# A change to a kernel

A Trainium2 kernel in Tile for eight cores. Each change is traced through the code before it is run; then its result is given, and at the end why.

## The inputs

From the reference program:

~~~python
kernel_name = 'mk_conv_seq_d1_conv_nchw64_aabca4'
~~~

The reference program's inputs, by name, type and shape, before any split over the cores:

~~~text
x: bfloat16 [2, 64, 96, 96]
L0_conv_n1_g: bfloat16 [64]
L0_conv_n1_b: bfloat16 [64]
L0_conv_w3: bfloat16 [64, 1, 3, 3]
L0_conv_b3: bfloat16 [64]
L0_conv_w5: bfloat16 [64, 1, 5, 5]
L0_conv_b5: bfloat16 [64]
L0_conv_w7: bfloat16 [64, 1, 7, 7]
L0_conv_b7: bfloat16 [64]
L0_conv_gate_w: bfloat16 [64, 64]
L0_conv_gate_b: bfloat16 [64]
L0_conv_proj_w: bfloat16 [64, 64]
L0_conv_proj_b: bfloat16 [64]
L0_conv_n2_g: bfloat16 [64]
L0_conv_n2_b: bfloat16 [64]
L0_conv_q_w: bfloat16 [64, 64]
L0_conv_q_b: bfloat16 [64]
L0_conv_k_w: bfloat16 [64, 64]
L0_conv_k_b: bfloat16 [64]
L0_conv_v_w: bfloat16 [64, 64]
L0_conv_v_b: bfloat16 [64]
~~~

## The kernel

This version passes the check below.

~~~python
import numpy as np
import concourse.bass as bass
import concourse.tile as tile
from concourse import mybir
from concourse.kernels.custom_comms.mesh import tile_mesh_allgather_device
from concourse.libnrt import PhysicalAddress, get_dma_mask_from_physical
from concourse.masks import make_identity
from concourse.replica_groups import logical_to_physical_core_id
FP = mybir.dt.float32
BF = mybir.dt.bfloat16
ACT = mybir.ActivationFunctionType
ALU = mybir.AluOpType
POOL = mybir.EngineType.Pool
SP = mybir.EngineType.SP
EPS = 1e-5
SHIFT = 0.8
L_MIN, L_LO, L_HI = 1e-30, 1e-26, 1e34
NT = 2304
NK = 9216
ONES2 = float(np.array([0x3F803F80], np.uint32).view(np.float32)[0])
def input_shard_spec():
    ch = (("core_b", "hbm"), None, None, None)
    return {"x": ("core_a", ("core_b", "hbm"), None, None), "L0_conv_w3": ch, "L0_conv_w5": ch, "L0_conv_w7": ch}
def _ranks(arm):
    r = arm.logical % 8
    base = arm.logical - r
    phys = [logical_to_physical_core_id(base + t, arm.node_id_4) for t in range(8)]
    pas = [PhysicalAddress.from_phys(p) for p in phys]
    masks = [get_dma_mask_from_physical(int(arm) % 128, p) for p in phys]
    return r, pas, masks
class _InOrder:
    def __init__(self, tc, eng):
        self._tc, self._eng = tc, eng
    def __getattr__(self, name):
        call = getattr(self._eng, name)
        def ordered(*args, **kwargs):
            return self._tc.keep_in_program_order(call(*args, **kwargs))
        return ordered
def kernel(tc, ins, outs):
    nc = tc.nc
    out = outs[0]
    ve, se, ge, te, sy = (_InOrder(tc, e) for e in (nc.vector, nc.scalar, nc.gpsimd, nc.tensor, nc.sync))
    P = {k.replace("L0_conv_", ""): v for k, v in ins.items()}
    x = P["x"]
    with tc.tile_pool(name="const", bufs=1) as cp, tc.tile_pool(name="work", bufs=2) as wp, \
            tc.tile_pool(name="pp", bufs=3) as pp, \
            tc.tile_pool(name="ps", bufs=1, space=bass.MemoryType.PSUM) as ps:
        def s_tile():
            return ps.tile([128, 1536], FP, name="s", bufs=2)
        def misc(shape, dt=FP):
            return ps.tile(shape, dt, name="misc", bufs=1)
        def lane(shape, dt=FP):
            return ps.tile(shape, dt, name="acc", bufs=1)
        KT = cp.tile([128, NK], BF, name="KT")
        ST = cp.tile([128, 4, 2, 4], FP, name="ST")
        FA = cp.tile([1, 8, 1], FP, name="FA")
        ST1 = cp.tile([128, 4, 2], FP, name="ST1")
        F = [cp.tile([128, 4, 117 if k == 0 else 96], BF, name=f"F{k}") for k in range(3)]
        XR = cp.tile([128, 12, 96], BF, name="XR")
        R = cp.tile([128, 4, NT], BF, name="R")
        with tc.collective(replica_groups=[list(range(8))], shared_outs=[KT[:], ST[:], R[:], FA[:], ST1[:], XR[:]] + [f[:] for f in F], sems=14) as cc:
            WRM = cp.tile([128, 512], BF, name="WRM")
            ve.memset(WRM[:].bitcast(FP), 0.0)
            H = cp.tile([128, 15, 102], BF, name="H")
            ve.memset(H[:, 0:1, :].bitcast(FP), 0.0)
            ve.memset(H[:, 12:13, :].bitcast(FP), 0.0)
            ve.memset(H[:, 1:12, 0:3], 0.0)
            ve.memset(H[:, 1:12, 99:102], 0.0)
            W7 = cp.tile([16, 49], BF, name="W7")
            W5 = cp.tile([16, 25], BF, name="W5")
            W3 = cp.tile([16, 9], BF, name="W3")
            MB = cp.tile([64, 5, 64], BF, name="MB")
            sy.dma_start(out=W7[:], in_=P["w7"].rearrange("c o a b -> c (o a b)"))
            sy.dma_start(out=W5[:], in_=P["w5"].rearrange("c o a b -> c (o a b)"))
            sy.dma_start(out=W3[:], in_=P["w3"].rearrange("c o a b -> c (o a b)"))
            def load_rows(eng, r):
                lo = 5 + r if r < 3 else r - 3
                k = 1 if r < 3 else 0
                eng.dma_start(out=H[16 * r:16 * r + 16, k:k + 12, 3:99],
                              in_=x[0].rearrange("c (k r) w -> r c k w", r=8)[lo, :, :, :])
            VN = ["n1_g", "n1_b", "b3", "b5", "b7", "gate_b", "proj_b", "n2_g", "n2_b", "q_b", "v_b"]
            VR = cp.tile([len(VN), 128], BF, name="VR")
            def load_vector(eng, j):
                eng.dma_start(out=VR[j:j + 1, 0:64], in_=P[VN[j]].rearrange("(o c) -> o c", o=1))
            for r in range(4):
                load_rows(sy, r)
            for j, n in ((0, "gate_w"), (1, "proj_w")):
                sy.dma_start(out=MB[0:64, j, :], in_=P[n][:, :])
            for j in range(5, len(VN)):
                load_vector(sy, j)
            for j, n in ((2, "q_w"), (3, "k_w"), (4, "v_w")):
                sy.dma_start(out=MB[0:64, j, :], in_=P[n][:, :])
            for r in range(4, 8):
                load_rows(ge, r)
            ident = cp.tile([128, 128], BF, name="ident")
            make_identity(nc, ident[:])
            WP = cp.tile([16, 23, 7], BF, name="WP")
            ve.memset(WP[:], 0.0)
            SEL = cp.tile([16, 1152], BF, name="SEL")
            ve.memset(SEL[:].bitcast(FP), 0.0)
            ep = cp.tile([128, 2], FP, name="ep")
            ve.memset(ep[:, 0:1], 0.0)
            ve.memset(ep[:, 1:2], EPS)
            nhalf = cp.tile([128, 1], FP, name="nhalf")
            ve.memset(nhalf[:], -0.5)
            DM = cp.tile([128, 1], FP, name="DM")
            se.activation(DM[:], nhalf[:], ACT.Tanh)
            one = cp.tile([128, 2], FP, name="one")
            ve.memset(one[:, 0:1], ONES2)
            ve.memset(one[:, 1:2], 0.0)
            Q = cp.tile([128, NT], BF, name="Q")
            se.copy(Q[64:128, :].bitcast(FP), one[64:128, 1:2].to_broadcast([64, NT // 2]))
            se.copy(KT[64:128, :].bitcast(FP), one[64:128, 0:1].to_broadcast([64, NK // 2]))
            ve.tensor_copy(SEL[:].rearrange("c (r d) -> c r d", r=8)[:, :, 0:16], ident[0:16, 0:16].rearrange("c (u d) -> c u d", u=1).to_broadcast([16, 8, 16]))
            I16 = cp.tile([128, 16], BF, name="I16")
            with nc.allow_low_precision("one term is not zero"):
                ve.tensor_reduce(out=I16[:], in_=ident[:].rearrange("p (r d) -> p d r", r=8), axis=mybir.AxisListType.X, op=ALU.add)
            def warm(n, bank=lane):
                w = bank([128, 512])
                for _ in range(n):
                    te.matmul(w[:], WRM[:, 0:128], WRM[:], start=True, stop=True)
            warm(7)
            MK = cp.tile([128, 4, 13], BF, name="MK")
            ve.memset(MK[:], 0.0)
            ve.memset(MK[:, 0:3, 3:10], 1.0)
            ve.memset(MK[0:48, 0, 3:10], 0.0)
            ve.memset(MK[0:48, 3, 3:10], 1.0)
            BD = cp.tile([128, 2, 128], BF, name="BD")
            ve.memset(BD[:], 0.0)
            on1 = cp.tile([128, 128], FP, name="on1")
            ve.memset(on1[:], 1326.0 / (64 * 9216))
            on2 = cp.tile([128, 128], FP, name="on2")
            ve.memset(on2[:], 1.0 / (512 * 1152))
            EPV = cp.tile([128, 32], FP, name="EPV")
            ve.memset(EPV[:], 0.0)
            ve.memset(EPV[:, 4:5], EPS * 512 * 1152 / 128)
            GY = cp.tile([128, 128], BF, name="GY")
            ve.memset(GY[:].bitcast(FP), 0.0)
            QA = cp.tile([128, 768], BF, name="QA")
            ve.memset(QA[64:128, :].bitcast(FP), 0.0)
            cs = cp.tile([128, 128], BF, name="cs")
            ve.memset(cs[:].bitcast(FP), 0.0)
            WVA = cp.tile([128, 128], BF, name="WVA")
            ve.memset(WVA[:].bitcast(FP), 0.0)
            LM = cp.tile([128, 390], BF, name="LM")
            ge.memset(LM[:].bitcast(FP), 0.0)
            ge.memset(LM[0:1, 64:390:65], L_MIN)
            on5 = cp.tile([128, 128], BF, name="on5")
            ge.memset(on5[:], 1.0)
            on4 = cp.tile([128, 1], FP, name="on4")
            ve.memset(on4[:], 1.0)
            on3 = cp.tile([64, 1], BF, name="on3")
            ve.memset(on3[:], 1.0)
            w7v = WP[:, 7:14, :]
            ve.tensor_copy(w7v, W7[:].rearrange("p (a b) -> p a b", a=7))
            ve.tensor_tensor(out=w7v[:, 1:6, 1:6], in0=w7v[:, 1:6, 1:6], in1=W5[:].rearrange("p (a b) -> p a b", a=5), op=ALU.add)
            ve.tensor_tensor(out=w7v[:, 2:5, 2:5], in0=w7v[:, 2:5, 2:5], in1=W3[:].rearrange("p (a b) -> p a b", a=3), op=ALU.add)
            wx = misc([128, 16, 7])
            for r in range(8):
                te.matmul(wx[:], SEL[:, 128 * r:128 * r + 128], WP[:, r:r + 16, :], start=(r == 0), stop=(r == 7))
            warm(4)
            WX = cp.tile([128, 2, 7, 8], FP, name="WX")
            for j in range(2):
                ve.tensor_copy(WX[:, j, :, :], wx[:, 8 * j:8 * j + 8, :].rearrange("p e d -> p d e"))
            D = [cp.tile([128, 7, 128], BF, name=f"D{j}") for j in range(2)]
            def taps(eng, j, a, b):
                n = (b - a) * 8
                eng.tensor_tensor(
                    out=D[j][:, a:b, :].rearrange("p d (e c) -> p (d e) c", c=16),
                    in0=I16[:].rearrange("p (u c) -> p u c", u=1).to_broadcast([128, n, 16]),
                    in1=WX[:, j, a:b, :].rearrange("p d (e u) -> p (d e) u", u=1).to_broadcast([128, n, 16]),
                    op=ALU.mult)
            taps(ve, 0, 0, 3)
            taps(ge, 1, 4, 7)
            for j in range(5):
                load_vector(ge, j)
            taps(ve, 0, 3, 7)
            taps(ve, 1, 0, 4)
            def rstd(tot, tag):
                m = cp.tile([128, 8], FP, name="m" + tag)
                if len(tot.shape) > 2:
                    ve.tensor_reduce(out=m[:, 0:2], in_=tot, axis=mybir.AxisListType.XY, op=ALU.add)
                else:
                    ve.tensor_tensor(out=m[:, 0:2], in0=tot, in1=ep[:], op=ALU.add)
                ve.scalar_tensor_tensor(out=m[:, 3:4], in0=m[:, 0:1], scalar=m[:, 0:1], in1=m[:, 1:2], op0=ALU.mult, op1=ALU.subtract, reverse1=True)
                ge.tensor_tensor(out=m[:, 4:5], in0=m[:, 3:4], in1=nhalf[:], op=ALU.pow)
                return m
            def affine(m, g, b):
                ve.tensor_tensor(out=m[:, 5:6], in0=g, in1=m[:, 4:5], op=ALU.mult)
                ve.tensor_tensor(out=m[:, 6:7], in0=m[:, 0:1], in1=m[:, 5:6], op=ALU.mult)
                ve.tensor_tensor(out=m[:, 7:8], in0=b, in1=m[:, 6:7], op=ALU.subtract)
            GP = [s_tile(), s_tile()]
            CV = [GP[0][:, 0:384], GP[1][:, 0:384]]
            Hk = H[:].rearrange("p (t k) w -> p t k w", k=3)
            def conv(k, j, dxs=range(7)):
                cv = CV[k].rearrange("p (t w) -> p t w", w=96)
                i = k + j
                for dx in dxs:
                    te.matmul(cv, D[j][:, dx, :], Hk[:, i // 3:i // 3 + 4, i % 3, dx:dx + 96], start=(j == 0 and dx == 0), stop=(j == 1 and dx == 6))
            def drain(k):
                se.copy(FS[k][:, :, 0:96], CV[k].rearrange("p (t w) -> p t w", w=96))
            FS = [cp.tile([128, 4, 117 if k == 0 else 96], BF, name=f"FS{k}") for k in range(3)]
            def peers4(arm):
                r, pas, masks = _ranks(arm)
                g0 = r - r % 4
                def dst(ap, t, sem):
                    return bass.Dst(ap, rid=pas[t].rid, pnc=pas[t].pnc, write_sem=cc.sems[sem].sem)
                return r % 4, [(d, g0 + (r + d) % 4) for d in (1, 2, 3)], [g0 + t for t in range(4)], dst
            def exchange(k):
                for arm in tc.SwitchCoreId([POOL], n=256):
                    q, _, team, dst = peers4(arm)
                    pieces = []
                    for e in range(8):
                        pr, t2_ = divmod(7 - e, 2)
                        for t in range(4):
                            pieces.append(([FS[k][16 * e:16 * e + 16, t, :]], [dst(F[k][64 * t2_ + 16 * q:64 * t2_ + 16 * q + 16, pr, :], team[t], 10 + k)]))
                    cc.remote_dma_fused([bass.RemoteDMATransfer(dma_engine_mask=0xFFFF, pieces=pieces)])
            for arm in tc.SwitchCoreId([POOL], n=256):
                q, _, team, dst = peers4(arm)
                pieces = []
                for u in range(24):
                    for t in range(4):
                        k, r = divmod(24 * t + u + 3, 8)
                        h = 64 * (u % 2) + 16 * q
                        pieces.append(([H[16 * r:16 * r + 16, k, 3:99]], [dst(XR[h:h + 16, u // 2, :], team[t], 13)]))
                cc.remote_dma_fused([bass.RemoteDMATransfer(dma_engine_mask=0xFFFF, pieces=pieces)])
            conv(0, 0)
            bs = cp.tile([128, 3, 6], FP, name="bs")
            hf = H[:, 0:13, :].rearrange("p k w -> p (k w)")
            for b in range(3):
                ve.bn_stats(out=bs[:, b, :], in_=hf[:, 442 * b:442 * b + 442])
            mv = ST1[:, 0, :]
            ve.bn_aggr(out=mv, in_=bs[:])
            ve.scalar_tensor_tensor(out=mv[:, 1:2], in0=mv[:, 0:1], scalar=mv[:, 0:1], in1=mv[:, 1:2], op0=ALU.mult, op1=ALU.add)
            for arm in tc.SwitchCoreId([POOL], n=256):
                _, others, _, dst = peers4(arm)
                cc.remote_dma_fused([bass.RemoteDMATransfer(dma_engine_mask=0xFFFF, srcs=[mv], dsts=[dst(ST1[:, d, :], t, 9) for d, t in others])])
            smp = misc([128, 3, 7])
            for j in range(2):
                for dx in range(7):
                    te.matmul(smp[:], D[j][:, dx, :], MK[:, j:j + 3, dx:dx + 7], start=(j == 0 and dx == 0), stop=(j == 1 and dx == 6))
            fm = FS[0][:, :, 96:117].rearrange("p t (k w) -> p t k w", k=3)
            for k in range(3):
                se.copy(fm[:, :, k, :], smp[:, 1:2, :].to_broadcast([128, 4, 7]))
            se.copy(fm[:, 0, 0, :], smp[:, 0, :])
            se.copy(fm[:, 3, 2, :], smp[:, 2, :])
            conv(0, 1)
            drain(0)
            exchange(0)
            conv(1, 0)
            cc.wait_inc(cc.sems[9], 48, acquire=[ST1[:, 1:4, :]])
            ve.tensor_copy(VR[:, 64:128], VR[:, 0:64])
            s1 = cp.tile([128, 2], FP, name="s1")
            ve.tensor_reduce(out=s1[:], in_=ST1[:].rearrange("p d f -> p f d"), axis=mybir.AxisListType.X, op=ALU.add)
            tp = lane([64, 2, 64], BF)
            te.transpose(tp[:, 0, :], MB[:, 0, :], ident[0:64, 0:64])
            te.transpose(tp[:, 1, :], MB[:, 1, :], ident[0:64, 0:64])
            vt = misc([128, 16])
            t1, vp = vt[:, 0:2], vt[:, 8:14].bitcast(BF)[:, 0:len(VN)]
            te.transpose(vp, VR[:], ident[0:len(VN), 0:len(VN)])
            te.matmul(t1, on1[:], s1[:], start=True, stop=True)
            conv(1, 1)
            cv2 = lane([128, 384])
            CV.append(cv2[:])
            conv(2, 0)
            VB = cp.tile([128, len(VN)], BF, name="VB")
            ve.tensor_copy(VB[:], vp)
            V = cp.tile([128, len(VN)], FP, name="V")
            ve.tensor_copy(V[:], VB[:])
            vec = {n: V[:, j:j + 1] for j, n in enumerate(VN)}
            bf = {n: VB[0:64, j:j + 1] for j, n in enumerate(VN)}
            m1 = rstd(t1, "1")
            cb = cp.tile([128, 1], FP, name="cb")
            ve.tensor_tensor(out=cb[:], in0=vec["b3"], in1=vec["b5"], op=ALU.add)
            ve.tensor_tensor(out=cb[:], in0=cb[:], in1=vec["b7"], op=ALU.add)
            affine(m1, vec["n1_g"], vec["n1_b"])
            A1, B1 = m1[:, 5:6], m1[:, 7:8]
            for t in range(2):
                h = slice(64 * t, 64 * t + 64)
                se.copy(BD[h, 0, h], tp[:, 0, :])
                se.mul(BD[h, 1, h], tp[:, 1, :], 0.5)
            drain(1)
            exchange(1)
            hgb = cp.tile([128, 1], FP, name="hgb")
            ve.tensor_scalar(out=hgb[:], in0=vec["gate_b"], scalar1=0.5, scalar2=None, op0=ALU.mult)
            GB = cp.tile([64, 64], BF, name="GB")
            kb = cp.tile([64, 1], FP, name="kb")
            gq = cp.tile([64, 3], FP, name="gq")
            CH = [(0, 4), (4, 4), (8, 2), (10, 2)]
            X2 = cp.tile([128, 1152], BF, name="X2")
            bs2 = ST[:, 0, :, :]
            JK = cp.tile([128, 384], BF, name="JK")
            fb = [cp.tile([128, 384], BF, name=f"fb{k}") for k in range(4)]
            fg = [cp.tile([128, 384], BF, name=f"fg{k}") for k in range(4)]
            th = [cp.tile([128, 384], BF, name=f"th{k}") for k in range(4)]
            ownv = KT[0:64, 0:NT].rearrange("p (i s w) -> p s i w", s=2, w=96)
            SB = cp.tile([128, 4, 3, 7], FP, name="SB")
            SX = cp.tile([128, 8, 96], FP, name="SX")
            def conv_bias():
                ve.tensor_scalar(out=SB[:].rearrange("p i k w -> p i (k w)"), in0=F[0][:, :, 96:117], scalar1=B1, scalar2=cb[:], op0=ALU.mult, op1=ALU.add)
            def expand(k):
                e = SX[:, 4 * k - 4:4 * k, :]
                se.copy(e[:, :, 3:93], SB[:, :, k, 3:4].to_broadcast([128, 4, 90]))
                se.copy(e[:, :, 0:3], SB[:, :, k, 0:3])
                se.copy(e[:, :, 93:96], SB[:, :, k, 4:7])
            def conv_out(k):
                i0, n = CH[k]
                f = F[i0 // 4][:, i0 % 4:i0 % 4 + n, 0:96]
                o = fb[k][:, 0:96 * n].rearrange("p (i w) -> p i w", w=96)
                if k:
                    ve.scalar_tensor_tensor(out=o, in0=f, scalar=A1, in1=SX[:, i0 - 4:i0 - 4 + n, :], op0=ALU.mult, op1=ALU.add)
                    return
                sb = SB[:, :, 0, :]
                ve.scalar_tensor_tensor(out=o[:, :, 3:93], in0=f[:, :, 3:93], scalar=A1, in1=sb[:, :, 3:4].to_broadcast([128, n, 90]), op0=ALU.mult, op1=ALU.add)
                ve.scalar_tensor_tensor(out=o[:, :, 0:3], in0=f[:, :, 0:3], scalar=A1, in1=sb[:, :, 0:3], op0=ALU.mult, op1=ALU.add)
                ve.scalar_tensor_tensor(out=o[:, :, 93:96], in0=f[:, :, 93:96], scalar=A1, in1=sb[:, :, 4:7], op0=ALU.mult, op1=ALU.add)
            def gate(k):
                w = 96 * CH[k][1]
                y = GB_[k]
                te.matmul(y, BD[:, 0, :], fb[k][:, 0:w], start=True, stop=True)
                se.activation(th[k][:, 0:w], y, ACT.Tanh, bias=hgb[:], scale=0.5)
            def gated(k):
                w = 96 * CH[k][1]
                ve.tensor_tensor(out=fg[k][:, 0:w], in0=th[k][:, 0:w], in1=fb[k][:, 0:w], op=ALU.mult)
            def proj(k):
                i0, n = CH[k]
                w = 96 * n
                y = PB_[k]
                te.matmul(y, BD[:, 1, :], fb[k][:, 0:w], start=True, stop=False)
                te.matmul(y, BD[:, 1, :], fg[k][:, 0:w], start=False, stop=True)
            def residual(k):
                i0, n = CH[k]
                w = 96 * n
                y = PB_[k]
                xo = X2[:, 96 * i0:96 * (i0 + n)]
                ve.scalar_tensor_tensor(out=xo, in0=y, scalar=vec["proj_b"], in1=XR[:, i0:i0 + n, :].rearrange("p i w -> p (i w)"), op0=ALU.add, op1=ALU.add, accum_out=bs2[:, 0, k:k + 1])
            def stats(k):
                i0, n = CH[k]
                se.activation(JK[:, 0:96 * n], X2[:, 96 * i0:96 * (i0 + n)], ACT.Square, accum_out=bs2[:, 1, k:k + 1])
            def own(k):
                i0, n = CH[k]
                for s in range(2):
                    (se.copy if k == 3 else ge.tensor_copy)(ownv[:, s, i0:i0 + n, :], X2[64 * s:64 * s + 64, 96 * i0:96 * (i0 + n)].rearrange("p (i w) -> p i w", w=96))
            GB_ = [GP[0][:, 512:896], GP[1][:, 512:896]]
            PB_ = [GP[0][:, 1024:1408], GP[1][:, 1024:1408]]
            def arrived(k):
                cc.wait_inc(cc.sems[10 + k], 64, acquire=[F[k][:]])
            arrived(0)
            conv_bias()
            conv_out(0)
            WVT = cp.tile([64, 128], BF, name="WVT")
            wm = misc([64, 256])
            tv, gp = wm[:, 0:32].bitcast(BF), wm[:, 64:128]
            te.transpose(tv, MB[0:64, 4, :], ident[0:64, 0:64])
            te.matmul(gp, MB[0:64, 2, :], MB[0:64, 3, :], start=True, stop=True)
            expand(1)
            expand(2)
            conv(2, 1, range(3))
            gate(0)
            conv(2, 1, range(3, 7))
            arrived(1)
            conv_out(1)
            drain(2)
            exchange(2)
            gate(1)
            ve.tensor_copy(WVT[:, 0:64], tv)
            ve.tensor_copy(WVT[:, 64:128], tv)
            ve.tensor_copy(GB[:], gp)
            ve.tensor_scalar(out=GY[0:64, 0:64], in0=gp, scalar1=vec["n2_g"][0:64], scalar2=None, op0=ALU.mult)
            gated(0)
            proj(0)
            cc.wait_inc(cc.sems[13], 64, acquire=[XR[:]])
            residual(0)
            stats(0)
            gated(1)
            g2, p2 = misc([128, 192]), lane([128, 192])
            GB_ += [g2[:], GP[0][:, 0:192]]
            PB_ += [p2[:], GP[1][:, 0:192]]
            arrived(2)
            conv_out(2)
            proj(1)
            gate(2)
            conv_out(3)
            gate(3)
            own(0)
            residual(1)
            gated(2)
            gated(3)
            stats(1)
            own(1)
            VT = cp.tile([128, 72, 66], BF, name="VT")
            def transpose_values(b, j0=0, j1=9, t=None, copy=ve.tensor_copy):
                t = misc([128, 9, 66], BF) if t is None else t
                for j in range(j0, j1):
                    te.transpose(t[:, j, :], KT[0:66, (9 * b + j) * 128:(9 * b + j + 1) * 128], ident[0:66, 0:66])
                copy(VT[:, 9 * b + j0:9 * b + j1, :], t[:, j0:j1, :])
            GRP = [(0, 768), (768, 768), (1536, 512), (2048, 256)]
            proj(2)
            residual(2)
            stats(2)
            proj(3)
            residual(3)
            stats(3)
            wu = misc([64, 4])
            up, kp = wu[:, 0:2], wu[:, 2:3]
            te.matmul(kp, MB[0:64, 3, :], bf["q_b"], start=True, stop=True)
            te.matmul(up[:, 0:1], GB[:], bf["n2_b"], start=True, stop=True)
            te.matmul(up[:, 1:2], GY[0:64, 0:64], on3[:], start=True, stop=True)
            own(2)
            own(3)
            q0 = s_tile()
            yv = q0[:, 0:768]
            for a, n in ((0, 512), (512, 256)):
                te.matmul(yv[:, a:a + n], GY[:], KT[:, a:a + n], start=True, stop=True)
            ve.tensor_scalar(out=gq[:, 0:1], in0=vec["n2_g"][0:64], scalar1=0.125, scalar2=None, op0=ALU.mult)
            ve.tensor_copy(kb[:], kp)
            ve.scalar_tensor_tensor(out=gq[:, 1:2], in0=up[:, 0:1], scalar=kb[:], in1=gq[:, 0:1], op0=ALU.add, op1=ALU.mult)
            ve.tensor_tensor(out=gq[:, 2:3], in0=up[:, 1:2], in1=gq[:, 0:1], op=ALU.mult)
            for arm in tc.SwitchCoreId([POOL], n=256):
                r, pas, masks = _ranks(arm)
                g0 = r - r % 4
                peers = [(d, g0 + (r + d) % 4) for d in (1, 2, 3)]
                def dst(ap, t, sem):
                    return bass.Dst(ap, rid=pas[t].rid, pnc=pas[t].pnc, write_sem=sem.sem)
                cc.remote_dma_fused([bass.RemoteDMATransfer(
                    dma_engine_mask=0xFFFF, srcs=[bs2],
                    dsts=[dst(ST[:, d, :, :], t, cc.sems[0]) for d, t in peers])])
                for s in range(2):
                    cc.remote_dma_fused([bass.RemoteDMATransfer(
                        dma_engine_mask=0xFFFF, srcs=[X2[64 * s:64 * s + 64, :]],
                        dsts=[dst(KT[0:64, NT * d + 1152 * s:NT * d + 1152 * s + 1152], t, cc.sems[d]) for d, t in peers])])
            cc.wait_inc(cc.sems[0], 48, acquire=[ST[:, 1:4, :, :]])
            for d in (1, 2, 3):
                cc.wait_inc(cc.sems[d], 32, acquire=[KT[0:64, NT * d:NT * d + NT]])
            warm(4)
            t2 = lane([128, 4, 2, 4])
            te.matmul(t2[:].rearrange("p d f k -> p (d f k)"), on2[:], EPV[:], start=True, stop=False)
            te.matmul(t2[:].rearrange("p d f k -> p (d f k)"), on2[:], ST[:].rearrange("p d f k -> p (d f k)"), start=False, stop=True)
            m2 = rstd(t2[:].rearrange("p d f k -> p f d k"), "2")
            transpose_values(0, t=q0[:, 1024:1321].bitcast(BF).rearrange("p (j f) -> p j f", j=9), copy=se.copy)
            ya = misc([128, 256])
            te.matmul(ya[:], GY[:], KT[:, 0:256], start=True, stop=True)
            h64 = slice(0, 64)
            sA = cp.tile([64, 6], FP, name="sA")
            ve.reciprocal(sA[:, 4:5], m2[h64, 3:4])
            ve.tensor_tensor(out=sA[:, 0:1], in0=gq[:, 0:1], in1=sA[:, 4:5], op=ALU.mult)
            ve.scalar_tensor_tensor(out=sA[:, 5:6], in0=m2[h64, 0:1], scalar=sA[:, 4:5], in1=gq[:, 2:3], op0=ALU.mult, op1=ALU.mult)
            ve.scalar_tensor_tensor(out=sA[:, 1:2], in0=gq[:, 1:2], scalar=m2[h64, 4:5], in1=sA[:, 5:6], op0=ALU.mult, op1=ALU.subtract)
            ve.scalar_tensor_tensor(out=cs[0:64, 64:65], in0=m2[h64, 3:4], scalar=-SHIFT, in1=m2[h64, 4:5], op0=ALU.mult, op1=ALU.mult)
            mp, sf = [], []
            def first_q(k):
                a, b = 256 * k, 256 * k + 256
                ve.tensor_scalar(out=Q[0:64, a:b], in0=yv[0:64, a:b], scalar1=sA[:, 0:1], scalar2=sA[:, 1:2], op0=ALU.mult, op1=ALU.add)
            def first_shift(k):
                a, b = 256 * k, 256 * k + 256
                if k == 0:
                    se.activation(QA[0:64, a:b], ya[0:64, :], ACT.Abs, bias=sA[:, 1:2], scale=sA[:, 0:1])
                elif k == 1:
                    se.activation(QA[0:64, a:b], Q[0:64, a:b], ACT.Abs)
                else:
                    ve.scalar_tensor_tensor(out=QA[0:64, a:b], in0=Q[0:64, a:b], scalar=-1.0, in1=Q[0:64, a:b], op0=ALU.mult, op1=ALU.max)
                mp.append((misc if k == 1 else lane)([128, 256]))
                te.matmul(mp[k][:], cs[:], QA[:, a:b], start=True, stop=True)
            def first_row(k):
                (ve.tensor_copy if k else se.copy)(Q[64:65, 256 * k:256 * k + 256], mp[k][64:65])
            def bank(g, shape, dt=FP):
                return (lane if g % 2 == 0 else misc)(shape, dt)
            def queries(g, lo, n):
                qa = QA[:, 256 * (lo // 256 % 2):]
                def first():
                    y = bank(g + 1, [128, n])
                    te.matmul(y[:], GY[:], KT[:, lo:lo + n], start=True, stop=True)
                    ve.tensor_scalar(out=Q[0:64, lo:lo + n], in0=y[0:64, :], scalar1=sA[:, 0:1], scalar2=sA[:, 1:2], op0=ALU.mult, op1=ALU.add)
                    ve.scalar_tensor_tensor(out=qa[0:64, 0:n], in0=Q[0:64, lo:lo + n], scalar=-1.0, in1=Q[0:64, lo:lo + n], op0=ALU.mult, op1=ALU.max)
                def second():
                    mm = bank(g + 1, [128, n])
                    te.matmul(mm[:], cs[:], qa[:, 0:n], start=True, stop=True)
                    ve.tensor_copy(Q[64:65, lo:lo + n], mm[64:65, :])
                return [first, second]
            def value_weights():
                affine(m2, vec["n2_g"], vec["n2_b"])
                ve.tensor_copy(B2b[:], m2[h64, 7:8])
                for t in range(2):
                    h = slice(64 * t, 64 * t + 64)
                    ve.tensor_scalar(out=WVA[h, h], in0=WVT[:, 0:64], scalar1=m2[h64, 5:6], scalar2=None, op0=ALU.mult)
                bp = misc([128, 1])
                te.matmul(bp[:], WVT[:], B2b[:], start=True, stop=True)
                ve.tensor_tensor(out=bv[:], in0=bp[:], in1=vec["v_b"], op=ALU.add)
            B2b = cp.tile([64, 1], BF, name="B2b")
            bv = cp.tile([128, 1], FP, name="bv")
            LT = cp.tile([128, 18], FP, name="LT")
            steps = [(g, i) for g, (lo, n) in enumerate(GRP) for i in range(72 * n // 1536)]
            Pt, accs, done = {}, {}, {}
            POW = [3, 4, 2, 2]
            PZ = cp.tile([128, sum(POW), 128], BF, name="PZ")
            EU = cp.tile([128, 1], FP, name="EU")
            ge.memset(EU[:], float(np.e))
            def width(z):
                g, i = steps[z]
                return 1536 - (128 * POW[g] if z + 1 == len(steps) or steps[z + 1][0] != g else 0)
            def power(u, z):
                g = next(g for g in range(4) if u < sum(POW[:g + 1]))
                lo, n = GRP[g]
                c = lo + n - 128 * (sum(POW[:g + 1]) - u)
                y = bank(steps[z][0] + 1, [128, 128])
                te.matmul(y[:], KT[:, 71 * 128:72 * 128], Q[:, c:c + 128], start=True, stop=True)
                zs = wp.tile([128, 128], FP, name="zs")
                ve.tensor_copy(zs[:], y[:])
                ge.tensor_tensor(out=PZ[:, u, :], in0=EU[:].to_broadcast([128, 128]), in1=zs[:], op=ALU.pow)
            def first_scores():
                p = pp.tile([128, 1536], BF, name="p")
                s0 = s_tile()
                def busy(n):
                    for _ in range(n):
                        te.matmul(s0[:, 1024:1536], WRM[:, 0:128], WRM[:], start=True, stop=True)
                busy(3)
                for job, k in ((first_q, 0), (first_shift, 0), (first_q, 1), (first_row, 0), (first_shift, 1), (first_q, 2), (first_shift, 2), (first_row, 1), (first_row, 2)):
                    job(k)
                    if job == first_shift and k == 0:
                        busy(1)
                    if job == first_row:
                        s = (lambda: s0, lambda: misc([128, 512]), lambda: lane([128, 512]))[k]()
                        for jj in range(2):
                            te.matmul(s[:, 256 * jj:256 * jj + 256], KT[:, jj * 128:jj * 128 + 128], Q[:, 256 * k:256 * k + 256], start=True, stop=True)
                        sf.append(s)
                for k in range(3):
                    se.activation(p[:, 512 * k:512 * k + 512], sf[k][:, 0:512], ACT.Exp)
                Pt[0] = p
            def scores(z):
                g, i = steps[z]
                lo, n = GRP[g]
                s = s_tile()
                W = width(z)
                for jj in range(1536 // n):
                    blk = i * (1536 // n) + jj
                    a, b = jj * n, min((jj + 1) * n, W)
                    cuts = sorted({a, max(a, b)} | {c for c in (512, 1024) if a < c < b})
                    for a, b in zip(cuts, cuts[1:]):
                        te.matmul(s[:, a:b], KT[:, blk * 128:(blk + 1) * 128], Q[:, lo + a - jj * n:lo + b - jj * n], start=True, stop=True)
                p = pp.tile([128, 1536], BF, name="p")
                w = 768 if z == len(steps) - 1 else W
                for a in range(0, W, w):
                    b = min(a + w, W)
                    se.activation(p[:, a:b], s[:, a:b], ACT.Exp)
                Pt[z] = p
            def values(z):
                g, i = steps[z]
                lo, n = GRP[g]
                if i == 0:
                    accs[g] = bank(g, [128, n // 128, 65])
                    te.matmul(accs[g][:].rearrange("p t f -> p (t f)"), on5[:], LM[:, 0:65 * (n // 128)], start=True, stop=False, skip_group_check=True)
                p = Pt.pop(z)
                for jj in range(1536 // n):
                    blk = i * (1536 // n) + jj
                    for t in range(n // 128):
                        c = jj * n + t * 128 if z else 512 * (t // 2) + 256 * jj + 128 * (t % 2)
                        w = p[:, c:c + 128] if c < width(z) else PZ[:, sum(POW[:g + 1]) - (1536 - c) // 128, :]
                        te.matmul(accs[g][:, t, :], w, VT[:, blk, 0:65],
                                         start=False, stop=(blk == 71), skip_group_check=True)
            def normalise(g):
                lo, n = GRP[g]
                acc, T = accs[g], n // 128
                l = LT[:, lo // 128:lo // 128 + T]
                rl = wp.tile([128, 6], FP, name="rl")
                ve.reciprocal(rl[:, 0:T], acc[:, :, 64])
                o = wp.tile([128, 6, 64], BF, name="o")
                ve.tensor_tensor(out=o[:, 0:T, :], in0=acc[:, :, 0:64], in1=rl[:, 0:T].rearrange("p (t u) -> p t u", u=1).to_broadcast([128, T, 64]), op=ALU.mult)
                ve.tensor_copy(l, acc[:, :, 64])
                done[g] = o
            def project(g):
                lo, n = GRP[g]
                U = n // 256
                os_ = wp.tile([128, 384], BF, name="os")
                def turn(u0, u1):
                    ot = bank(g, [128, U, 128], BF)
                    for u in range(u0, u1):
                        te.transpose(ot[:, u, :], done[g][:, 2 * u:2 * u + 2, :].rearrange("p t f -> p (t f)"), ident[:])
                    ve.tensor_copy(os_[:, 128 * u0:128 * u1], ot[:, u0:u1, :].rearrange("p u f -> p (u f)"))
                def part():
                    pv = bank(g, [128, 128 * U])
                    te.matmul(pv[:], WVA[:], os_[:, 0:128 * U], start=True, stop=True)
                    for t in range(2):
                        h = slice(64 * t, 64 * t + 64)
                        r, x2 = (a[0:64, lo:lo + n].rearrange("c (u t f) -> t c u f", t=2, f=128)[t] for a in (R[:, 0, :], KT))
                        ve.scalar_tensor_tensor(out=r, in0=pv[h, :].rearrange("p (u f) -> p u f", f=128), scalar=bv[h, :], in1=x2, op0=ALU.add, op1=ALU.add)
                return [lambda u=u: turn(u, u + 1) for u in range(U)] + [part, lambda: send(g)]
            def send(g):
                lo, n = GRP[g]
                sl = slice(lo, lo + n)
                for arm in tc.SwitchCoreId([POOL, SP], n=256):
                    r, pas, masks = _ranks(arm)
                    if r == 0:
                        cc.wait_inc(cc.sems[4 + g], sum(16 if pas[t].phys // 4 == pas[0].phys // 4 else 8 for t in range(1, 8)), acquire=[R[:, :, sl]])
                        nc.sync.dma_start(out=out.rearrange("b c (q r) w -> (b c) q (r w)", q=4)[:, :, sl], in_=R[:, :, sl])
                    else:
                        cc.remote_dma_fused([bass.RemoteDMATransfer(
                            dma_engine_mask=masks[0], srcs=[R[0:64, 0, sl]],
                            dsts=[bass.Dst(R[64 * (r // 4):64 * (r // 4) + 64, r % 4, sl], rid=pas[0].rid, pnc=pas[0].pnc, write_sem=cc.sems[4 + g].sem)])])
            side = {}
            first = [z for z, (g, i) in enumerate(steps) if i == 0] + [len(steps)]
            def at(z, jobs, d=2):
                for k, job in enumerate(jobs):
                    side.setdefault(z + d * k, []).append(job)
            z = 0
            for b in range(1, 8):
                at(z, [lambda b=b: transpose_values(b, 0, 5), lambda b=b: transpose_values(b, 5, 9)])
                z += 4 if b < 3 else 3
            at(z, [value_weights])
            for k in range(4):
                at(z + 1 + 2 * k, queries(0, 768 + 192 * k, 192), 1)
            for k in range(2):
                at(first[1] + 18 + 4 * k, queries(1, 1536 + 256 * k, 256))
            at(first[1] + 27, queries(1, 2048, 256))
            for u in range(sum(POW)):
                z = 1 + 28 * u // 3
                at(z, [lambda u=u, z=z: power(u, z)])
            first_scores()
            scores(1)
            for z, (g, i) in enumerate(steps):
                if z + 2 < len(steps):
                    scores(z + 2)
                for job in side.get(z, []):
                    job()
                values(z)
                if z + 1 == len(steps):
                    normalise(g)
                    for job in project(g):
                        job()
                elif steps[z + 1][0] != g:
                    normalise(g)
                    at(z + 3, project(g), 2 if g < 2 else 1)
            GL = cp.tile([128, 18], FP, name="GL")
            gn = cp.tile([128, 1], FP, name="gn")
            ve.tensor_scalar(out=GL[:], in0=LT[:], scalar1=L_LO, scalar2=None, op0=ALU.is_ge)
            ve.scalar_tensor_tensor(out=GL[:], in0=LT[:], scalar=L_HI, in1=GL[:], op0=ALU.is_le, op1=ALU.mult, accum_out=gn[:])
            gc = lane([1, 1])
            te.matmul(gc[:], gn[:], on4[:], start=True, stop=True)
            FL = cp.tile([1, 1], FP, name="FL")
            ve.tensor_copy(FL[:], gc[:])
            cc.remote_dma_broadcast_einops(FA[:], FL[:], remote_sem=cc.sems[8], repeat="R p f -> S p R f")
            cc.wait_inc(cc.sems[8], 16, acquire=[FA[:]])
            fs = cp.tile([1, 1], FP, name="fs")
            ve.tensor_reduce(out=fs[:], in_=FA[:].rearrange("p r f -> p (r f)"), axis=mybir.AxisListType.X, op=ALU.add)
            BAD = cp.tile([1, 1], mybir.dt.int32, name="BAD")
            ve.tensor_scalar(out=BAD[:], in0=fs[:], scalar1=8.0 * NT, scalar2=None, op0=ALU.is_lt)
        bad = nc.values_load(BAD[0:1, 0:1], min_val=0, max_val=1)
        with tc.If(bad > 0, preferred_fallthrough_block=False):
            OT = cp.tile([64, NT], BF, name="OT")
            FR = cp.tile([64, 8, NT], BF, name="FR")
            with tc.For_i(0, NT, 128) as lo:
                q = wp.tile([128, 128], BF, name="fq")
                nc.vector.tensor_copy(q[:], Q[:, bass.ds(lo, 128)])
                mx = wp.tile([128, 8], FP, name="mx")
                nc.vector.memset(mx[:, 6:7], -3e38)
                with tc.For_i(0, NK, 1536) as k0:
                    s = s_tile()
                    for b in range(0, 1536, 512):
                        nc.tensor.matmul(s[:, b:b + 512], q[0:64, :], KT[0:64, bass.ds(k0 + b, 512)], start=True, stop=True)
                    nc.vector.tensor_reduce(out=mx[:, 0:1], in_=s[:], axis=mybir.AxisListType.X, op=ALU.max)
                    nc.vector.tensor_tensor(out=mx[:, 6:7], in0=mx[:, 6:7], in1=mx[:, 0:1], op=ALU.max)
                nm = wp.tile([128, 1], BF, name="nm")
                nc.vector.tensor_scalar(out=nm[:], in0=mx[:, 6:7], scalar1=-1.0, scalar2=None, op0=ALU.mult)
                mr = misc([128, 128])
                nc.tensor.matmul(mr[64:65, :], nm[:], ident[:], start=True, stop=True)
                nc.vector.tensor_copy(q[64:65, :], mr[64:65, :])
                sm = wp.tile([128, 65], FP, name="sm")
                nc.vector.memset(sm[:], 0.0)
                with tc.For_i(0, 72, 6) as b0:
                    s = s_tile()
                    for j in range(6):
                        nc.tensor.matmul(s[:, 128 * j:128 * j + 128], KT[:, bass.ds(b0 * 128 + 128 * j, 128)], q[:], start=True, stop=True)
                    p = pp.tile([128, 1536], BF, name="p")
                    nc.scalar.activation(p[:, 0:768], s[:, 0:768], ACT.Exp)
                    acc = lane([128, 65])
                    for j in range(6):
                        nc.tensor.matmul(acc[:], p[:, 128 * j:128 * j + 128], VT[:, bass.ds(b0 + j, 1), 0:65].rearrange("p o f -> p (o f)"), start=(j == 0), stop=(j == 5))
                    nc.vector.tensor_tensor(out=sm[:], in0=sm[:], in1=acc[:], op=ALU.add)
                nc.vector.reciprocal(mx[:, 7:8], sm[:, 64:65])
                o = wp.tile([128, 64], BF, name="fo")
                nc.vector.tensor_scalar(out=o[:], in0=sm[:, 0:64], scalar1=mx[:, 7:8], scalar2=None, op0=ALU.mult)
                ot = misc([64, 128], BF)
                nc.tensor.transpose(ot[:], o[:], ident[:])
                os_ = wp.tile([64, 128], BF, name="fs")
                nc.vector.tensor_copy(os_[:], ot[:])
                pv = misc([64, 128])
                nc.tensor.matmul(pv[:], WVA[0:64, 0:64], os_[:], start=True, stop=True)
                nc.vector.scalar_tensor_tensor(out=OT[:, bass.ds(lo, 128)], in0=pv[:], scalar=bv[0:64, :], in1=KT[0:64, bass.ds(lo, 128)], op0=ALU.add, op1=ALU.add)
            tile_mesh_allgather_device(tc, FR[:], OT[:], "R p f -> S p R f", replica_groups=[list(range(8))])
            for b in range(2):
                nc.sync.dma_start(out=out[b].rearrange("c (q r) w -> c q (r w)", q=4), in_=FR[:, 4 * b:4 * b + 4, :])
~~~

## The check

Each version is built for the chip and then run in the instruction-level simulator with its race detector on. The run must end, and the outputs must be finite and agree with the reference within bounds. A version can fail by a data race, a semaphore race, a deadlock, NaN or inf, wrong values, a read of memory that it has not written, or a refusal by the build. The simulator fills memory that was never written with NaN and refuses most reads of bytes that still belong to an earlier tile. Tile gives a tile its slot at its first write; tiles of one tag take their slots in the order in which the code first writes them, while other ready work may be reordered; a deadlock over slots is found when the kernel is built.

## Change 1, to the kernel above

~~~diff
--- before.py
+++ after.py
@@ -491,22 +491,23 @@
             LT = cp.tile([128, 18], FP, name="LT")
             steps = [(g, i) for g, (lo, n) in enumerate(GRP) for i in range(72 * n // 1536)]
             Pt, accs, done = {}, {}, {}
-            POW = [3, 4, 2, 2]
-            PZ = cp.tile([128, sum(POW), 128], BF, name="PZ")
+            POW = [3, 4, 0, 4]
+            PZ = [cp.tile([128, 128 * max(u, 1)], BF, name=f"PZ{g}") for g, u in enumerate(POW)]
             EU = cp.tile([128, 1], FP, name="EU")
             ge.memset(EU[:], float(np.e))
             def width(z):
                 g, i = steps[z]
                 return 1536 - (128 * POW[g] if z + 1 == len(steps) or steps[z + 1][0] != g else 0)
-            def power(u, z):
-                g = next(g for g in range(4) if u < sum(POW[:g + 1]))
+            def power(g, z):
                 lo, n = GRP[g]
-                c = lo + n - 128 * (sum(POW[:g + 1]) - u)
-                y = bank(steps[z][0] + 1, [128, 128])
-                te.matmul(y[:], KT[:, 71 * 128:72 * 128], Q[:, c:c + 128], start=True, stop=True)
-                zs = wp.tile([128, 128], FP, name="zs")
-                ve.tensor_copy(zs[:], y[:])
-                ge.tensor_tensor(out=PZ[:, u, :], in0=EU[:].to_broadcast([128, 128]), in1=zs[:], op=ALU.pow)
+                w = 128 * POW[g]
+                y = bank(steps[z][0] + 1, [128, w])
+                for a in range(0, w, n):
+                    b = min(a + n, w)
+                    te.matmul(y[:, a:b], KT[:, (71 - (w - 1) // n + a // n) * 128:(72 - (w - 1) // n + a // n) * 128], Q[:, lo + n - (b - a):lo + n], start=True, stop=True)
+                zs = wp.tile([128, 512], FP, name="zs")
+                ve.tensor_copy(zs[:, 0:w], y[:])
+                ge.tensor_tensor(out=PZ[g][:], in0=EU[:].to_broadcast([128, w]), in1=zs[:, 0:w], op=ALU.pow)
             def first_scores():
                 p = pp.tile([128, 1536], BF, name="p")
                 s0 = s_tile()
@@ -554,7 +555,7 @@
                     blk = i * (1536 // n) + jj
                     for t in range(n // 128):
                         c = jj * n + t * 128 if z else 512 * (t // 2) + 256 * jj + 128 * (t % 2)
-                        w = p[:, c:c + 128] if c < width(z) else PZ[:, sum(POW[:g + 1]) - (1536 - c) // 128, :]
+                        w = p[:, c:c + 128] if c < width(z) else PZ[g][:, c - width(z):c - width(z) + 128]
                         te.matmul(accs[g][:, t, :], w, VT[:, blk, 0:65],
                                          start=False, stop=(blk == 71), skip_group_check=True)
             def normalise(g):
@@ -606,14 +607,13 @@
                 at(z, [lambda b=b: transpose_values(b, 0, 5), lambda b=b: transpose_values(b, 5, 9)])
                 z += 4 if b < 3 else 3
             at(z, [value_weights])
-            for k in range(4):
-                at(z + 1 + 2 * k, queries(0, 768 + 192 * k, 192), 1)
+            for k, (a, b) in enumerate([(3, 5), (7, 9), (12, 15), (18, 21)]):
+                at(a, queries(0, 768 + 192 * k, 192), b - a)
             for k in range(2):
                 at(first[1] + 18 + 4 * k, queries(1, 1536 + 256 * k, 256))
             at(first[1] + 27, queries(1, 2048, 256))
-            for u in range(sum(POW)):
-                z = 1 + 28 * u // 3
-                at(z, [lambda u=u, z=z: power(u, z)])
+            for g, z in ((0, 1), (1, 29), (3, 67)):
+                at(z, [lambda g=g, z=z: power(g, z)])
             first_scores()
             scores(1)
             for z, (g, i) in enumerate(steps):
~~~

### Trace

1. The hunks in order.
 - POW goes from [3,4,2,2] to [3,4,0,4]. `PZ` becomes four SBUF tiles `PZ0..PZ3` of 384, 512, 128 and 512 bf16 columns.
 - `power(u, z)` becomes `power(g, z)`: one PSUM tile of 128·POW[g] fp32, one to two matmuls, a `zs` tile widened to [128,512], and one GpSimd pow.
 - `values` indexes `PZ[g]` by `c - width(z)`.
 - `queries(0, ...)` moves from steps 24..31 to (3,5), (7,9), (12,15), (18,21). `power` runs at z = 1, 29, 67 for g = 0, 1, 3.

2. Step layout. Counts are 72·n/1536 = 36, 36, 24, 12, so the groups start at 0, 36, 72, 96 and the last step is 107. New `width`: step 35 gives 1152, step 71 gives 1024, step 95 gives 1536, step 107 gives 1024; all others 1536.

3. Does `scores` survive a width that removes two whole blocks? At z=107, n=256.
 - jj=0..3 end at 256, 512, 768, 1024.
 - jj=4 has a=1024, b=min(1280,1024)=1024, so `cuts` is [1024] and the zip is empty.
 - jj=5 has a=1280, b=1024, `max(a, b)`=1280, again one entry.
 - The Exp pieces are 0:768 and 768:1024, all written by jj 0..3.
 
 For z=95, n=512, all three blocks are written in full.

4. Does `power` compute the columns that `values` takes?
 - g=0: w=384, n=768. One trip, block 71-383//768=71, `Q` 384:768. At z=35, jj=1 (block 71), c=768+128t; t=3,4,5 give offsets 0,128,256, queries 384..767. Match.
 - g=1: w=512, block 71, `Q` 1024:1536. At z=71, t=2..5 give c=1024..1408, offsets 0..384, queries 1024..1535. Match.
 - g=3: w=512, n=256. a=0 takes block 71-1+0=70, `Q` 2048:2304; a=256 takes block 71 with the same queries. At z=107, jj=4 is block 66+4=70 with c=1024,1152, offsets 0,128; jj=5 is block 71 with offsets 256,384. Match.
 - g=2: POW is 0 and no c reaches 1536, so `PZ2` is neither written nor read; its tile() call alone takes no slot.

5. Are the operands legal? `y` is at most [128,512] fp32, 2 KiB, one bank, which the Trainium skill's PSUM page gives as the limit for one matmul output. For g=3 two matmuls with start=True share the bank; the second clears the bits and not the data, and nothing accumulates, so the first half stays. `ve.tensor_copy` moves PSUM to SBUF, and GpSimd reads only `EU` and `zs`, both SBUF fp32. `EU` is broadcast to w, matching `zs[:, 0:w]` and the width of `PZ[g]`. A stationary slice of `PZ[g]` is [128,128] bf16, as `p[:, c:c + 128]` is.

6. Is every `Q` column written before `power` reads it?
 - z=1 reads 384:768. `first_scores` precedes the loop, and `first_q` 0..2 and `first_row` 0..2 write 0:768 on rows 0..64; rows 65..127 were zeroed by `se.copy(Q[64:128, :]...`.
 - z=29 reads 1024:1536. `queries` covers 768, 960, 1152, 1344 (+192); the last `second` runs at z=21.
 - z=67 reads 2048:2304. `at(first[1] + 27, ...)` puts `first` at 63 and `second` at 65.
 
 `KT` blocks 70 and 71 were acquired by the waits on sems 1..3 and their rows 64..127 are ones.

7. Do the earlier `queries` damage `QA`? lo//256%2 for 768, 960, 1152, 1344 is 1, 1, 0, 1, so 256:448 is reused. The pairs 3/5, 7/9, 12/15, 18/21 never overlap, so each `second` reads its own `first`. `first_shift` uses of `QA` end before z=0, and a write after an earlier matmul read is an ordinary tracked dependency. Their inputs `GY`, `cs`, `sA` and `KT[:, 768:1536]` all exist before the loop, and nothing from `value_weights` at 23 is needed. Scores for group 1 are first issued at z=34, after 21.

8. Can the one-slot PSUM tags lock up?
 - misc, group 0: `accs[0]` is in lane. `transpose_values` runs at 0,2,4,6,8,10,11,13,14,16,17,19,20,22, `value_weights` at 23, `queries` at 3,5,7,9,12,15,18,21, `power` at 1 and 29. Each job takes the tile, writes it by PE and drains it by Vector within that job; no tile lives between jobs. Before them, `sf[1]` is read by Exp in `first_scores`.
 - `accs[1]` takes misc at z=36, after 29.
 - lane at z=67: `steps[67][0]` is 1, bank(2) is lane. `accs[0]` ended with `normalise` at 35, `project(0)` used lane at 38,40,42,44, `queries(1, ...)` at 54..65; `accs[2]` is first written at 72. Free.
 - misc in group 2: `project(1)` at 74,76,78,80; `accs[3]` at 96. The old misc uses at 84 and 94 are gone.

9. Could PE wait on a pow that itself waits on PE? The pow for `PZ[0]` follows step 1 and is read at step 35; for `PZ[1]`, 29 against 71; for `PZ[3]`, 67 against 107. Each pow depends only on `zs`, whose matmul stands earlier on PE. `zs` has two slots and three uses, far apart. GpSimd also issues `send(0)` at 46, which waits on `R`, written by step 44's Vector work; no cycle.

10. Python names: the new loops rebind a, b, g, z at kernel scope. The lambdas bind `g=g, z=z`, `queries` gets arguments, and the main loop rebinds z and g. No closure reads the rebound a or b.

11. Space: `PZ` grows from 2816 to at most 3072 bytes per partition and `zs` by 2·1536. Growth is about 3.3 KiB against large tiles such as `FR` at 36 KiB, `KT` and `R` at 18 KiB each; the sum stays far from 208 KiB.

12. Weighing. No fault stands. The riskiest new access is the g=3 split over blocks 70 and 71, closed by `(71 - (w - 1) // n + a // n)` meeting `c - width(z)`. The remaining doubt is the never-touched `PZ2`, on which the Trainium skill does not say. The forecast is that the check is passed.

Verdict before the run: it passes the check (chance of passing: 90 in 100).

### Result

The version passed the check.

## Why change 1 passed

A near version produced NaN or inf:

~~~text
concourse.bass_interp.WorkerFailure: Worker process crashed during simulation: 2 (exit code 1)
Worker 2 raised bass_rust.NonfiniteError: the PE array's copy of I-5710's weights has 1 nonfinite elements, 0.006103515625%
~~~

From that version to this one:

~~~diff
--- before.py
+++ after.py
@@ -613,5 +613,5 @@
                 at(first[1] + 18 + 4 * k, queries(1, 1536 + 256 * k, 256))
             at(first[1] + 27, queries(1, 2048, 256))
-            for g, z in ((0, 1), (1, 29), (3, 64)):
+            for g, z in ((0, 1), (1, 29), (3, 67)):
                 at(z, [lambda g=g, z=z: power(g, z)])
             first_scores()
~~~

The place that could most easily break is the order between the last `queries` pair and the single `power(3)` call. That call reads `Q[:, lo + n - (b - a):lo + n]`, which is columns 2048:2304, including the shift row, partition 64.

`at(first[1] + 27, queries(1, 2048, 256))` puts `first` at step 63 and, with the default spacing of 2, `second` at 65. Only `second` writes `Q[64:65, lo:lo + n]`. The entry `(3, 67)` places the read after it.

The near version differs only in `(3, 64)`. There the read falls between the two halves: rows 0..63 are new, but row 64 still holds the zeros of `se.copy(Q[64:128, :].bitcast(FP), ...)`. Tile keeps that program order as a read followed by a write, so no race is reported. The scores come out unshifted, and `ge.tensor_tensor(..., op=ALU.pow)` likely overflowed for one score.

The message fits. One nonfinite element at 0.006103515625% is 1 of 16384, one 128 by 128 weight tile, likely a `PZ[3]` slice loaded in `values`. The message names I-5710 but no buffer.

The rule comes from the code: every row of `Q` that a score matmul contracts must be final before the matmul is issued.

On a chip. No chip run of this version is shown, and a pass in the simulator leaves that open.

The trace in hindsight. Step 6 decided it: "`first` at 63 and `second` at 65", against the read at 67. It did not say that row 64 held zeros in between, and step 12 ranked the split over blocks 70 and 71 as riskier.

Step 8 is false in "The old misc uses at 84 and 94 are gone": `1 + 28 * u // 3` gives 75, 85 and 94 for u = 8, 9, 10, all group 2 and so misc. Step 9 is false in "depends only on `zs`": the pow also reads `EU`, written by an earlier `ge.memset`. Neither changes the outcome.

Step 11 gave no total for "far from 208 KiB". The pass settles that space and the untouched `PZ2` for this build.

To carry over. When scattered small jobs that read a staged buffer are merged and moved, check the read against the last writer of every row it contracts; a row prefilled with zeros leaves neither a race nor an unwritten read to report.
